# A change to a kernel

A Trainium2 kernel in raw Bass for eight cores. Each change is traced through the code before it is run; then its result is given, and at the end why.

## The inputs

From the reference program:

~~~python
kernel_name = 'mk_early_fusion_embed_d2_tok_img1024_r4_cbd2b0'
~~~

The reference program's inputs, by name, type and shape, before any split over the cores:

~~~text
x: float32 [4, 3, 224, 224]
x_txt: int32 [4, 512]
mask_BS_i1_0: int32 [4, 512]
L0_tok_weight: float32 [256, 768]
L0_tok_class_token: float32 [1, 1, 256]
L0_tok_pos_embedding: float32 [1, 1, 256]
L0_txt_emb: float32 [28, 256]
L0_txt_pca_lookup: float32 [28, 20]
L0_txt_proj_w: float32 [20, 256]
L0_txt_proj_b: float32 [256]
L0_txt_fus_w: float32 [512, 256]
L0_txt_fus_b: float32 [256]
L0_txt_ln_g: float32 [256]
L0_txt_ln_b: float32 [256]
L0_attn_Wqkv: float32 [256, 768]
L0_attn_Wproj: float32 [256, 256]
L0_attn_lambda_q1: float32 [128]
L0_attn_lambda_k1: float32 [128]
L0_attn_lambda_q2: float32 [128]
L0_attn_lambda_k2: float32 [128]
L0_ffn_w_gate: float32 [1024, 256]
L0_ffn_w_up: float32 [1024, 256]
L0_ffn_w_down: float32 [256, 1024]
L1_attn_Wq: float32 [16, 256, 64]
L1_attn_bq: float32 [16, 64]
L1_attn_Wk: float32 [16, 256, 64]
L1_attn_bk: float32 [16, 64]
L1_attn_Wv: float32 [16, 256, 64]
L1_attn_bv: float32 [16, 64]
L1_attn_Wc: float32 [1024, 256]
L1_attn_bc: float32 [256]
L1_ffn_norm1_w: float32 [256]
L1_ffn_w1: float32 [1024, 256]
L1_ffn_act_scale: float32 [1]
L1_ffn_act_bias: float32 [1]
L1_ffn_norm2_w: float32 [1024]
L1_ffn_w2: float32 [256, 1024]
~~~

## The kernel

This version passes the check below. Parts that the changes do not touch are left out, as marked.

~~~python
from contextlib import ExitStack
import concourse.bass as bass
from concourse import mybir
F32 = mybir.dt.float32
BF16 = mybir.dt.bfloat16
F32R = mybir.dt.float32r
I32 = mybir.dt.int32
ALU = mybir.AluOpType
ACT = mybir.ActivationFunctionType
AX = mybir.AxisListType
P = 128
NCORES = 8
# ... lines 13 to 21 left out
NT = -(-T // P)
TP = NT * P
TAIL = T - (NT - 1) * P
TILES = NT
D = 256
DC = D // P
# ... lines 28 to 32 left out
OWN = P // 2
OWN_TAIL = (TAIL + 1) // 2
OWN_T = (NT - 1) * OWN + OWN_TAIL
OTHER_T = T - OWN_T
OWN_TILES = -(-OWN_T // P)
class Kernel:
    def __init__(self, nc, args, out, ctx):
# ... lines 40 to 49 left out
        self.hown = self.sb(ctx, "h_own", [P, OWN_TILES, D], F32)
# ... lines 51 to 79 left out
    def place_parts(self):
        ctx, self.stage = self.ctx, "all_"
        self.wq_parts, self.wk_parts = [[self.sb(ctx, f"{w}_{n}", [P, 2, DC, 2, DK], F32) for n in PARTS] for w in ("wq", "wk")]
        self.perm, self.sel = self.sb(ctx, "perm", [P, 2, P], F32), self.sb(ctx, "sel", [P, OWN], F32)
        self.later = self.sb(ctx, "later", [P, 2, P], BF16)
        self.n1, self.n2, self.sab = self.sb(ctx, "n1", [P, D], F32), self.sb(ctx, "n2", [P, FF], F32), self.sb(ctx, "sab", [P, 2], F32)
    def weight_parts(self, eng, m, s_upper, before, s_rest):
        both = ((self.wq, self.wq_parts), (self.wk, self.wk_parts))
        for w, parts in both:
            upper_part(eng, parts[0][:, m % 2, :, :, :], w[:, :, 2 * m:2 * m + 2, :]).then_inc(s_upper, 1)
        eng.wait_ge(s_upper, before + 2)
        for w, parts in both:
            rest_part(eng, parts[1][:, m % 2, :, :, :], w[:, :, 2 * m:2 * m + 2, :], parts[0][:, m % 2, :, :, :]).then_inc(s_rest, 1)
# ... lines 93 to 125 left out
WEIGHTS = ["L0_tok_weight", "L0_ffn_w_gate", "L0_ffn_w_up", "L0_ffn_w_down", "L1_ffn_w1", "L1_ffn_w2"]
# ... lines 127 to 166 left out
        q, kk, both = slice(0, 4), slice(4, 5), slice(0, 5)
# ... lines 168 to 185 left out
class Front:
    def __init__(self, k, heads, ctx):
        k.stage = "front_"
        rows = [k.a[n].shape[0] // P for n in WEIGHTS]
        cols = [k.a[n].shape[1] for n in WEIGHTS]
        self.rows, self.cols = rows, cols
        self.x = k.sb(ctx, "x", [P, HALF * PATCH], F32)
        self.w = [k.sb(ctx, f"w{i}", [P, rows[i], cols[i]], F32) for i in range(6)]
        self.tern = [k.sb(ctx, f"tern{i}", [P, rows[i], cols[i] + (P // 2 - PX_BLOCK if i == TOK else 0)], BF16) for i in range(6)]
# ... lines 195 to 205 left out
def stage_embed(k, front):
# ... lines 207 to 210 left out
    with ExitStack() as ctx:
# ... lines 212 to 262 left out
        s_len, s_rlen, s_fp, s_fu, s_own = sem("window_lengths"), sem("lengths_inverted"), sem("fused_pe"), sem("fused_ready"), sem("own_part")
# ... lines 264 to 268 left out
        with nc.Block() as block:
# ... lines 270 to 288 left out
            def _(pool):
# ... lines 290 to 312 left out
                pool.tensor_scalar(one_pass(oh[:, LEAD:LEAD + TXT]), ids[:, :], io_f[:, 0:1], None, ALU.is_equal).then_inc(s_tx, 1)
# ... lines 314 to 318 left out
                pool.tensor_tensor(one_pass(win[:, LEAD:LEAD + TXT]), mk[:, :], moh[:, 2:TXT + 2], ALU.add).then_inc(s_win, 1)
# ... lines 320 to 328 left out
            def _(act):
# ... lines 330 to 347 left out
                act.activation(embT[:, :, :], ps_tab[:, 0:DC * VOC].rearrange("p (c v) -> p c v", c=DC), ACT.Copy).then_inc(s_tbl, 1)
                act.activation(projT[:, :, :], ps_tab[:, 64:64 + DC * 20].rearrange("p (c v) -> p c v", c=DC), ACT.Copy).then_inc(s_tbl, 1)
                act.activation(pcaT[:, :], ps_tab[0:20, 128:128 + VOC], ACT.Copy).then_inc(s_tbl, 1)
# ... lines 351 to 354 left out
                act.activation(pp[:, :], ps_o[0:20, 0, 0:D], ACT.Copy).then_inc(s_tbl, 1)
# ... lines 356 to 358 left out
                act.activation(one_pass(tab1[0][:, :]), ps_o[0:VOC, 1, 0:D], ACT.Copy).then_inc(s_tbl, 1)
                act.wait_ge(s_trt, 4)
                act.activation(one_pass(tab2[0][:, :]), ps_tab[0:VOC, 0:D], ACT.Copy).then_inc(s_tbl, 1)
                def tok_out(g):
                    act.wait_ge(s_tr, g + 1)
                    act.activation(tokT[:, 4 * g:4 * g + 4, :], ps_t[:, g % 2, :].rearrange("p (a c) -> p a c", c=D), ACT.Copy).then_inc(s_ev, 1)
                for g in range(2):
                    tok_out(g)
                for t in range(NX):
                    act.wait_ge(s_fp, t + 1)
                    act.activation(fused[:, t, :], ps_o[:, t % 2, 0:D], ACT.Copy).then_inc(s_own, 1)
# ... lines 370 to 376 left out
            def _(dve):
# ... lines 378 to 418 left out
                for n, (tab, made) in enumerate(((tab1, ps_o[0:VOC, 1, 0:D]), (tab2, ps_tab[0:VOC, 0:D]))):
                    dve.wait_ge(s_tbl, 5 + n)
                    rest_part(dve, tab[1][:, :], made, tab[0][:, :]).then_inc(s_tbr, 1)
# ... lines 422 to 429 left out
                for t in range(NX):
                    dve.wait_ge(s_own, t + 1)
# ... lines 432 to 468 left out
            def _(pe):
# ... lines 470 to 518 left out
                def text(t):
                    if t >= 2:
                        pe.wait_ge(s_fu, t - 1)
                    for words, tab, cols in ((oh, tab1, slice(0, D)), (win, tab2, slice(D, 2 * D))):
                        for n, part in enumerate(tab):
                            last = pe.matmul(ps_o[:, t % 2, cols], one_pass(words[:, P * t:P * (t + 1)]), one_pass(part[:, :]), start=(n == 0), stop=(n == 1))
# ... lines 525 to 550 left out
def weight_unit(dve, k, front, which, ps_sum, s_tot, s_unit):
    lo, hi = which[0], which[-1] + 1
    dve.wait_ge(s_tot, 1)
    for i in which:
        dve.tensor_scalar(k.unit[:, i:i + 1], ps_sum[:, i:i + 1], 1.0 / (front.rows[i] * P * front.cols[i]), QEPS,
# ... lines 556 to 596 left out
PIECES = sorted(((j, q, n, B_AT[u] + c) for u, t in enumerate(B_TILES) for j, q, n, c in t), key=lambda x: (x[1] >= 512, x[0]))
# ... lines 598 to 607 left out
def stage_qkv(k, front):
# ... lines 609 to 611 left out
    with ExitStack() as ctx:
# ... lines 613 to 616 left out
        xn, xT, o = sb("xn", [P, TILES, D]), sb("xT", [P, 2, D]), sb("o", [P, TILES, 768])
# ... lines 618 to 623 left out
        s_xn, s_tr, s_xT, s_mm, s_oq, s_okv = sem("normed"), sem("turned"), sem("xT_ready"), sem("projected"), sem("q_out"), sem("kv_out")
# ... lines 625 to 637 left out
        with nc.Block() as block:
# ... lines 639 to 680 left out
            def _(act):
                norm_root(act, k, TILES, mv, sd, s_st, s_sd)
                def x_out(t):
# ... lines 684 to 686 left out
                    act.activation(xT[:, t % 2, :], ps_x[:, t % 2, 0:D], ACT.Copy).then_inc(s_xT, 1)
# ... lines 688 to 691 left out
                def weights_out(n):
                    act.wait_ge(s_wt, n + 1)
                    act.activation(jobs[n][2], ps_w[:, n % 2, :], ACT.Copy).then_inc(s_wev[0], 1)
# ... lines 695 to 697 left out
                for t in range(TILES):
# ... lines 699 to 701 left out
                    act.activation(o[:, t, 0:512], ps_q[:, t % 2, :], ACT.Copy).then_inc(s_oq, 1)
# ... lines 703 to 707 left out
            def _(pe):
                pe.matmul(ps_sum[:, FFN_WEIGHTS[0]:6], k.onesf[:, :], front.asum[:, FFN_WEIGHTS[0]:6], start=True, stop=True).then_inc(s_tot, 1)
                pe.wait_ge(front.s_wqkv, 16)
                def turn(t):
                    pe.wait_ge(s_xn, t + 1)
                    if t >= 2:
                        pe.wait_ge(s_xT, t - 1)
# ... lines 715 to 717 left out
                def project(t):
                    pe.wait_ge(s_xT, t + 1)
# ... lines 720 to 724 left out
                    for c in range(DC):
                        pe.matmul(ps_q[:, t % 2, :], xT[:, t % 2, c * P:(c + 1) * P], wqkv[:, c, 0:512], start=(c == 0), stop=(c == DC - 1))
                    for c in range(DC):
                        last = pe.matmul(ps_kv[:, t % 2, 0:256], xT[:, t % 2, c * P:(c + 1) * P], wqkv[:, c, 512:768], start=(c == 0), stop=(c == DC - 1))
# ... lines 729 to 744 left out
def stage_heads(k, front):
    nc, a = k.nc, k.a
    k.stage = "heads_"
    with ExitStack() as ctx:
# ... lines 749 to 779 left out
        with nc.Block() as block:
# ... lines 781 to 788 left out
            def _(pool):
# ... lines 790 to 801 left out
                def period(g):
                    s = g % 2
                    if 1 <= g <= NG:
                        pool.wait_ge(s_exp, 20 * g)
                        for piece in DIAGONAL:
                            _, _, cols, at = PIECES[piece]
                            block = e[:, 1 - s, :, at:at + min(P, cols)]
                            pool.affine_select(out=block, in_=block, compare_op=ALU.is_ge, fill=0.0, base=0,
                                               pattern=[[0, QH], [1, min(P, cols)]], channel_multiplier=-1).then_inc(s_sel, 1)
# ... lines 811 to 823 left out
            def _(act):
                def q_out(n, r):
                    act.wait_ge(s_Q, n + 1)
                    act.activation(qT[0:96, r, :], psQ[0:96, 0:TP], ACT.Copy).then_inc(s_qT, 1)
                def m_out(n, r):
                    act.wait_ge(s_M, n + 1)
                    act.activation(qT[96:98, r, 0:T + 1], psMb[96:98, 0:T + 1], ACT.Copy).then_inc(s_mT, 1)
# ... lines 831 to 854 left out
            def _(dve):
# ... lines 856 to 875 left out
                def maxima(n, s, between):
                    if n == 0:
                        dve.wait_ge(front.s_mask, 2)
                    for u, tile in enumerate(A_TILES):
                        dve.wait_ge(s_A, AU * n + u + 1)
                        for i, k0, cols, at in tile:
                            rows, bank = Q_ROWS[i], (AU * n + u) % 3
                            scores, far = psA[0:rows, bank, at:at + cols], mpart[0:rows, s, i % 2:i % 2 + 1]
                            if k0 + cols < Q_END[i]:
                                last = dve.tensor_reduce(far, scores, AX.X, ALU.max, negate=True)
                            else:
# ... lines 887 to 889 left out
                                last = dve.tensor_tensor_reduce(masked[0:rows, M_AT[i]:M_AT[i] + cols], scores, mask[0:rows, end - cols:end], -1.0, far if k0 else 3e38,
# ... lines 891 to 950 left out
            def _(pe):
# ... lines 952 to 971 left out
                def a_tile(n, r, s, u):
# ... lines 973 to 977 left out
                    for i, k0, cols, at in A_TILES[u]:
                        rows = Q_ROWS[i]
                        last = pe.matmul(psA[0:rows, bank, at:at + cols], qT[0:96, r, Q_AT[i]:Q_AT[i] + rows], kT[0:96, s, k0:k0 + cols],
                                         start=True, stop=True)
                    last.then_inc(s_A, 1)
                def scores_b(n, r, s, u):
# ... lines 984 to 987 left out
                    for j, q0, cols, at in B_TILES[u]:
                        last = pe.matmul(psB[:, (r + u) % 2, at:at + cols], kT[:, s, j * P:(j + 1) * P], qT[:, r, q0:q0 + cols],
                                         start=True, stop=True)
                    last.then_inc(s_B, 1)
                def pv(g, s, piece):
                    j, q0, cols, at = PIECES[piece]
# ... lines 994 to 998 left out
                    if q0 == j * P:
                        pe.wait_ge(s_sel, NT * g + DIAGONAL.index(piece) + 1)
                    bank, c0 = q0 // 512, q0 % 512
                    final = piece == len(PIECES) - 1 or PIECES[piece + 1][1] // 512 != bank
                    for r in range(QH):
                        last = pe.matmul(psO[32 * r:32 * r + 32, bank, c0:c0 + cols], v[:, s, j, :], e[:, s, r, at:at + cols],
# ... lines 1005 to 1060 left out
def stage_proj(k):
    nc, a = k.nc, k.a
    k.stage = "proj_"
    with ExitStack() as ctx:
# ... lines 1065 to 1073 left out
        s_T, s_aT, s_Y, s_yT = sem("turned"), [sem(f"aT_ready{c}") for c in range(DC)], sem("projected"), [sem(f"yT_ready{c}") for c in range(DC)]
# ... lines 1075 to 1080 left out
        with nc.Block() as block:
# ... lines 1082 to 1101 left out
            def _(dve):
                def slot_masks():
# ... lines 1104 to 1106 left out
                    dve.tensor_scalar(k.perm[:, :, :], k.slot_row[:, :, :], row_f[:, 0:1], None, ALU.is_equal).then_inc(s_perm, 1)
                    for n in range(2):
                        dve.tensor_scalar(k.later[:, n, :], k.slot_row[:, n, :], k.slot_col[:, n:n + 1], NEG, ALU.is_lt, ALU.mult).then_inc(s_later, 1)
                    dve.memset(k.sel[:, :], 0.0).then_inc(s_later, 1)
                    dve.wait_ge(s_later, 3)
                    dve.wait_ge(s_perm, 1)
                    dve.tensor_copy(k.sel[:, 0:OWN_TAIL], k.perm[:, 1, 0:OWN_TAIL]).then_inc(s_perm, 1)
# ... lines 1114 to 1128 left out
            def _(act):
                act.wait_ge(s_T, 1)
                act.activation(aT[:, 0, :].rearrange("p (two n) -> p two n", two=2), psT[:, 0:2, 0:TP // 2], ACT.Copy).then_inc(s_aT[0], 1)
                for c in range(DC):
                    act.wait_ge(s_Y, 2 * c + 2)
                    act.activation(yT[:, c, 512:T], psY[:, 2 * c + 1, 0:T - 512], ACT.Copy).then_inc(s_yT[c], 1)
                for t in range(TILES):
                    act.wait_ge(s_zt, t + 1)
                    act.activation(zT[:, t, :], psT[:, t % 4, 0:D], ACT.Copy).then_inc(s_zT, 1)
# ... lines 1138 to 1140 left out
            def _(pe):
# ... lines 1142 to 1146 left out
                for m in range(DC):
                    for i, (q0, q1) in enumerate(Y_PIECES):
                        for c in range(DC):
                            pe.wait_ge(s_aT[c], 1)
                            last = pe.matmul(psY[:, 2 * m + i, 0:q1 - q0], wp[:, c, m * P:(m + 1) * P], aT[:, c, q0:q1],
# ... lines 1152 to 1174 left out
def stage_ffn(k, second):
    nc, a = k.nc, k.a
    k.stage = "ffn1_" if second else "ffn0_"
    h, TL = (k.hown, OWN_TILES) if second else (k.h, TILES)
    with ExitStack() as ctx:
# ... lines 1180 to 1187 left out
        xT = sb("xT", [P, 2, D], BF16)
# ... lines 1189 to 1209 left out
        s_xh, s_ss, s_xr, s_xq = sem("normed"), sem("squares"), sem("rounded"), sem("xq_ready")
        s_magic = sem("magic")
        s_xt, s_xT, s_G, s_sg, s_hm = sem("x_turned"), sem("xT_ready"), sem("products"), sem("gate_ready"), sem("hidden_ready")
# ... lines 1213 to 1217 left out
        with nc.Block() as block:
# ... lines 1219 to 1226 left out
            def _(dve):
# ... lines 1228 to 1272 left out
                def rounded(t):
                    if t == 0 or not second and t < TL:
                        dve.tensor_scalar(xh[:, t, :], xh[:, t, :], inv[:, t:t + 1], MAGIC, ALU.mult, ALU.add).then_inc(s_xr if t else s_x0, 1)
# ... lines 1276 to 1278 left out
                def hidden(t, s):
                    for half in range(2):
                        cols = slice(512 * half, 512 * half + 512)
                        if second:
# ... lines 1283 to 1285 left out
                            dve.scalar_tensor_tensor(out=v0[:, s, cols], in0=sg[:, half, :], scalar=sab[:, 0:1], in1=sg[:, half, :],
                                                     op0=ALU.mult, op1=ALU.mult).then_inc(s_v0, 1)
                            dve.wait_ge(s_v0, 2 * t + half + 1)
                            dve.scalar_tensor_tensor(out=hm[:, s, cols], in0=v0[:, s, cols], scalar=sab[:, 1:2], in1=n2[:, cols],
                                                     op0=ALU.add, op1=ALU.mult).then_inc(s_hm, 1)
                        else:
                            dve.wait_ge(s_sg, 2 * t + half + 1)
                            dve.wait_ge(s_G, 2 * t + half + 1)
                            dve.tensor_tensor(hm[:, s, cols], sg[:, half, :], psU[:, half, :], ALU.mult).then_inc(s_hm, 1)
# ... lines 1295 to 1319 left out
                def last_hidden():
# ... lines 1321 to 1323 left out
                    for half in range(2):
                        cols = slice(512 * half, 512 * half + 512)
                        dve.wait_ge(s_hr, n + half + 1)
                        dve.tensor_scalar(hq[:, n % 2, cols], hr[:, n % 2, cols], -MAGIC, None, ALU.add).then_inc(s_hq, 1)
# ... lines 1328 to 1357 left out
            def _(act):
                magic = uc[:, 1:2]
                def round_up(b):
                    act.wait_ge(s_magic, 1)
                    act.wait_ge(s_sm, 1 + 9 * (b + 1))
                    for t in range(1, TL):
                        act.activation(xh[:, t, :], xh[:, t, :], ACT.Identity, bias=magic, scale=inv[:, t:t + 1]).then_inc(s_xr, 1)
                func = ACT.Relu if second else ACT.Silu
                def x_out(t, s):
# ... lines 1367 to 1369 left out
                    act.activation(xT[:, s, :], psX[:, 0:D], ACT.Copy).then_inc(s_xT, 1)
# ... lines 1371 to 1382 left out
                def rounding(t, s):
# ... lines 1384 to 1386 left out
                    for cols in HALVES if t == LAST else (slice(0, FF),):
                        act.activation(hr[:, s, cols], hm[:, s, cols], ACT.Identity, bias=magic[:, 0:1], scale=col[:, s, 6:7]).then_inc(s_hr, 1)
                def h_out(t, s):
                    if t < LAST:
                        act.wait_ge(s_ht, t + 1)
                        act.activation(hT[:, s, :], psH[:, :], ACT.Copy).then_inc(s_hT, 1)
                        return
                    for half, ps_ in enumerate((psH, psX)):
                        act.wait_ge(s_ht, t + half + 1)
                        act.activation(hT[:, s, HALVES[half]], ps_[:, 0:512], ACT.Copy).then_inc(s_hT, 1)
# ... lines 1397 to 1435 left out
            def _(pool):
# ... lines 1437 to 1439 left out
                def token_out(t):
                    if t < TL:
                        pool.wait_ge(s_xr, t)
# ... lines 1443 to 1455 left out
            def _(pe):
                def turn_x(t, s):
                    pe.wait_ge(s_xq, t + 1)
                    pe.wait_ge(s_xT, t)
# ... lines 1460 to 1462 left out
                def up(t, s):
                    pe.wait_ge(s_xT, t + 1)
                    for half in range(2):
# ... lines 1466 to 1469 left out
                        for w_, ps_ in ((firstT, psG), (upT, psU)):
                            if w_ is None:
                                continue
                            for c in range(DC):
                                last = pe.matmul(ps_[:, (2 * t + half) % G_BANKS, :], xT[:, s, c * P:(c + 1) * P], w_[:, c, 512 * half:512 * half + 512],
# ... lines 1475 to 1515 left out
PARTS = ("upper", "rest")
def one_pass(x):
    return x.bitcast(F32R)
def upper_part(eng, out, x):
    return eng.tensor_copy(one_pass(out), x)
def rest_part(eng, out, x, upper):
    return eng.tensor_tensor(one_pass(out), x, upper, ALU.subtract)
PAIRS = 8
DK = 64
KW = [T - P * j for j in range(NT)]
K_ROWS = [P] * (NT - 1) + [TAIL]
Q_OWN = [OWN_T - OWN * j for j in range(NT)]
SLOTS = [(OWN, OWN)] * (NT - 1) + [(OWN_TAIL, TAIL - OWN_TAIL)]
BANK = 512
ORDER = "S0 q V0 V1 S1 k S2 S3 K v S4 V2 S5 V3 V4 V5 R W".split()
FIRST_ORDER = "S0 q S1 k S2 S3 K S4 S5 v R".split()
LAST_ORDER = "S0 u V0 S1 V1 V2 S2 S3 W L0 V3 V4 V5 L1 S4 L2 L3 S5 W+ L4 L5 W++".split()
def period_steps(it):
    if it in (0, PAIRS - 1):
        return FIRST_ORDER if it == 0 else LAST_ORDER
    return [what for what in ORDER if what != "v" or it < PAIRS - 2]
S_BANK = [(0, 2), (0, 2), (0, 1), (2, 3), (0, 1), (2, 3)]
S_FREE = [0, 2, 3, 4, 6, 8]
NQ = 2 * OWN_T
SPLIT_PIECES = [((0, OWN_T + 1), (OWN_T + 1, NQ - OWN_T - 1)),
                ((OWN, Q_OWN[1] + 1), (OWN_T + OWN - 1, Q_OWN[1] + 1))]
MASKS = [((0, 0, OWN), (OWN_T, OWN, 1), (OWN_T + 1, OWN + 1, OWN - 1)),
         ((0, 0, OWN), (Q_OWN[1], None, 1), (Q_OWN[1] + 1, None, 1), (Q_OWN[1] + 2, OWN, OWN))]
MASKS += [((0, 0, n0), (Q_OWN[j], n0, n1)) for j, (n0, n1) in enumerate(SLOTS) if j >= len(MASKS)]
WIDTH = [KW[j] + 2 * (j == 1) for j in range(NT)]
K_AT = [sum(WIDTH[:j]) for j in range(NT)]
E_AT = [sum(Q_OWN[:j]) for j in range(NT)]
E_COLS = max(E_AT[j] + WIDTH[j] for j in range(NT))
SPLIT_KEYS = len(SPLIT_PIECES) * P
assert all(n % 2 == 0 and q0 % 2 == 0 for pieces in SPLIT_PIECES for q0, n in pieces)
def scores_at(j):
    return BANK - SPLIT_PIECES[j][0][1] if j < len(SPLIT_PIECES) else 0
def stage_attn1(k, heads):
    nc, a = k.nc, k.a
    k.stage = "attn1_"
    with ExitStack() as ctx:
        sb = lambda n, s, t=F32: k.sb(ctx, n, s, t)
        sem = lambda n: k.sem(ctx, n)
        rstd = sb("rstd", [P, TILES])
        xn = k.att
        HALF_T = OWN_T + OWN_T % 2
        room = heads.raw[:, :, :, :, :].rearrange("p g c t d -> p (g c t d)")
        xT = room[:, 0:DC * TP].rearrange("p (c n) -> p c n", c=DC)
        q = room[:, DC * TP:DC * TP + 2 * NQ].rearrange("p (s n) -> p s n", s=2)
        kk = room[:, DC * TP + 2 * NQ:DC * TP + 2 * NQ + 2 * T].rearrange("p (s n) -> p s n", s=2)
        q_parts, k_parts = [sb(f"q_{n}", [P, 2, NQ]) for n in PARTS], [sb(f"k_{n}", [P, 2, SPLIT_KEYS]) for n in PARTS]
        mask, masked = sb("mask", [P, sum(WIDTH)], BF16), sb("masked_scores", [P, 4, WIDTH[0]])
        x_parts = [sb(f"xT_{n}", [P, DC, TP]) for n in PARTS]
        wq_parts, wk_parts = k.wq_parts, k.wk_parts
        wv, wc, bq, bk, bv, bc = k.wv, k.wc, k.bq, k.bk, k.bv, k.bc
        perm, sel, later = k.perm, k.sel, k.later
        v, vp = sb("v", [P, 2, NT, P]), sb("vp", [P, 2, NT, DK])
        vl = xn[:, 0:NT // 2, :].rearrange("p a n -> p (a n)").rearrange("p (hh t d) -> p hh t d", hh=2, d=DK)
        negm, sums, rs = sb("negm", [P, 2, 12]), sb("sums", [P, 2, 12]), sb("rs", [P, 2, 12])
        e = sb("e", [P, 2, 2, E_COLS])
        hT = sb("hT", [P, 2, OWN_TILES * P])
        psS = k.ps(ctx, "psS", [P, 4 * BANK], F32)
        psO = k.ps(ctx, "psO", [P, BANK], F32)
        psP = k.ps(ctx, "psP", [P, 2 * BANK], F32)
        psL = k.ps(ctx, "psL", [P, BANK], F32)
        s_rcl, s_vl, s_pvl = sem("last_recips"), sem("last_vp_ready"), sem("last_pv")
        s_rs, s_init, s_mask = sem("rstd"), sem("constants"), sem("mask_ready")
        s_wu, s_wr, s_xu, s_xr, s_qu, s_qr, s_ku, s_kr = [sem(n) for n in ("w_upper_ready", "w_rest_ready", "xT_upper_ready", "xT_rest_ready",
                                                                  "q_upper_ready", "q_rest_ready", "k_upper_ready", "k_rest_ready")]
        s_xn, s_tr, s_xT, s_pick, s_own = sem("normed"), sem("turned"), sem("xT_ready"), sem("own_picked"), sem("own_copied")
        s_q, s_k, s_v, s_qo, s_ko, s_vo = sem("q_made"), sem("k_made"), sem("v_made"), sem("q_out"), sem("k_out"), sem("v_out")
        s_S, s_max, s_exp, s_rcp, s_vp = sem("scores"), sem("maxima"), sem("exps"), sem("recips"), sem("vp_ready")
        s_pv, s_hT, s_W, s_h = sem("pv"), sem("hT_ready"), sem("out_projected"), sem("h_added")
        def has(it, what):
            of = it + 1 if what in ("q", "k", "K", "v") else it - 1 if what[0] == "V" else of_out(it, what) if what[0] == "W" else it
            return 0 <= of < PAIRS
        def of_out(it, what):
            return it - 2 + what.count("+")
        def steps():
            for it in range(-1, PAIRS):
                for what in period_steps(it):
# ... lines 1597 to 1602 stand in the diff
            @block.sync
            def _(sp):
                k.load_ffn1(sp)
            @block.gpsimd
            def _(pool):
                pool.memset(hT[:, :, OWN_T:OWN_TILES * P], 0.0).then_inc(s_init, 1)
                pool.memset(sums[:, :, :], 1.0).then_inc(s_init, 1)
                pool.memset(rs[:, :, :], 0.0).then_inc(s_init, 1)
                pool.memset(mask[:, :], 0.0).then_inc(s_init, 1)
                pool.wait_ge(s_init, 4)
                for j in range(NT):
                    for a0, c0, n in MASKS[j]:
                        n = min(n, WIDTH[j] - a0)
                        part = mask[:, K_AT[j] + a0:K_AT[j] + a0 + n]
                        if c0 is None:
                            pool.memset(part, NEG).then_inc(s_mask, 1)
                        else:
                            pool.tensor_copy(part, k.later[:, j // (NT - 1), c0:c0 + n]).then_inc(s_mask, 1)
                def rests(m):
                    s = m % 2
                    if m:
                        pool.wait_ge(s_qu, m + 1)
                        rest_part(pool, q_parts[1][:, s, :], q[:, s, :], q_parts[0][:, s, :]).then_inc(s_qr, 1)
                    pool.wait_ge(s_ku, m + 1)
                    rest_part(pool, k_parts[1][:, s, :], kk[:, s, 0:SPLIT_KEYS], k_parts[0][:, s, :]).then_inc(s_kr, 1)
                rests(0)
                pool.wait_ge(s_own, 1)
                pool.tensor_tensor(k.hown[:, :, :], k.hown[:, :, :], bc[:, :].unsqueeze(1).to_broadcast([P, OWN_TILES, D]), ALU.add).then_inc(s_h, 1)
                for m in range(PAIRS - 1):
                    s = m % 2
                    rests(m + 1)
                    if m + 2 < PAIRS:
                        pool.wait_ge(s_k, m + 1)
                        k.weight_parts(pool, m + 2, s_wu, 2 * m, s_wr)
                    pool.wait_ge(s_vo, m + 1)
                    pool.wait_ge(s_rcp, m + 1)
                    if m >= 1:
                        pool.wait_ge(s_pv, m)
                    for hh in range(2):
                        ins = pool.tensor_tensor(vp[:, hh, :, :], v[:, s, :, hh * DK:(hh + 1) * DK],
                                                 rs[:, s, :].rearrange("p (j two) -> p two j", two=2)[:, hh, :].unsqueeze(2).to_broadcast([P, NT, DK]),
                                                 ALU.mult)
                    ins.then_inc(s_vp, 1)
                s = (PAIRS - 1) % 2
                pool.wait_ge(s_vo, PAIRS)
                for j in range(NT):
                    pool.wait_ge(s_rcl, j + 1)
                    pool.tensor_tensor(vl[:, :, j, :], v[:, s, j, :].rearrange("p (hh d) -> p hh d", hh=2),
                                       rs[:, s, 2 * j:2 * j + 2].unsqueeze(2).to_broadcast([P, 2, DK]), ALU.mult).then_inc(s_vl, 1)
            @block.scalar
# ... lines 1653 to 1660 stand in the diff
                    if what[0] == "S":
                        j = int(what[1])
                        rows, w = K_ROWS[j], WIDTH[j]
                        for hh in range(2):
                            u = 2 * j + hh
                            act.wait_ge(s_max, 12 * it + u + 1)
                            if j == 0 and hh == 0 and it >= 2:
                                act.wait_ge(s_pv, it - 1)
                            if j > 0:
                                act.wait_ge(s_exp, 12 * it + u - 1)
                            act.activation(e[0:rows, s, hh, E_AT[j]:E_AT[j] + w], masked[0:rows, u % 4, 0:w], ACT.Exp,
                                           bias=negm[0:rows, s, u:u + 1], scale=-1.0, accum_out=sums[0:rows, s, u:u + 1]).then_inc(s_exp, 1)
                    elif what == "k":
                        m = it + 1
                        act.wait_ge(s_k, m + 1)
                        made = psP[:, made_at:made_at + T] if m else psS[:, 2 * BANK + made_at:2 * BANK + made_at + T]
                        act.activation(kk[:, 1 - s, :], made, ACT.Identity, bias=bk[:, m:m + 1]).then_inc(s_ko, 1)
                    elif what == "V5":
                        act.wait_ge(s_pv, it)
                        if it >= 3:
                            act.wait_ge(s_W, it - 2)
                        act.activation(hT[:, 1 - s, 0:OWN_T], psO[:, 0:OWN_T], ACT.Copy).then_inc(s_hT, 1)
                    elif what == "L5":
                        act.wait_ge(s_pvl, 1)
                        act.wait_ge(s_W, it - 1)
                        act.activation(hT[:, s, 0:OWN_T], psL[:, 0:OWN_T], ACT.Copy).then_inc(s_hT, 1)
            @block.vector
            def _(dve):
                dve.reciprocal(rstd[:, :], k.sd[:, :]).then_inc(s_rs, 1)
                dve.wait_ge(s_rs, 1)
                for t in range(TILES):
# ... lines 1692 to 1703 stand in the diff
                    s = it % 2
                    o = 1 - s
                    m = it + 1
                    if what[0] == "S":
                        j = int(what[1])
                        rows, w = K_ROWS[j], WIDTH[j]
                        for hh in range(2):
                            u, b0 = 2 * j + hh, BANK * S_BANK[j][hh] + scores_at(j)
                            dve.wait_ge(s_S, 6 * it + j + 1)
                            if 12 * it + u >= 4:
                                dve.wait_ge(s_exp, 12 * it + u - 3)
                            dve.tensor_tensor_reduce(masked[0:rows, u % 4, 0:w], psS[0:rows, b0:b0 + w], mask[0:rows, K_AT[j]:K_AT[j] + w], -1.0, 3e38,
                                                     ALU.add, ALU.min, negm[0:rows, s, u:u + 1]).then_inc(s_max, 1)
                    elif what == "q":
                        dve.wait_ge(s_q, m + 1)
                        full = (NT - 1) * OWN
                        out = q[:, o, 0:2 * OWN_T].rearrange("p (two n) -> p two n", two=2)
                        dve.tensor_scalar(out[:, :, 0:full].rearrange("p two (c n) -> p two c n", n=OWN),
                                          psP[:, made_at:made_at + 2 * full].rearrange("p (c two n) -> p two c n", two=2, n=OWN),
                                          bq[:, m:m + 1], DK ** -0.5, ALU.add, ALU.mult)
                        dve.tensor_scalar(out[:, :, full:OWN_T], psP[:, made_at + 2 * full:made_at + 2 * OWN_T].rearrange("p (two n) -> p two n", two=2),
                                          bq[:, m:m + 1], DK ** -0.5, ALU.add, ALU.mult).then_inc(s_qo, 1)
                    elif what == "k":
                        dve.wait_ge(s_qo, m + 1)
                        upper_part(dve, q_parts[0][:, o, :], q[:, o, :]).then_inc(s_qu, 1)
                        if m == 0:
# ... lines 1730 to 1735 stand in the diff
                        if what == "u":
                            m = it
                        dve.wait_ge(s_v, m + 1)
                        if m >= 2:
                            dve.wait_ge(s_vp, m - 1)
                        dve.tensor_tensor(v[:, m % 2, :, :], psP[:, 0:TP].rearrange("p (c n) -> p c n", n=P),
                                          bv[:, m * P:(m + 1) * P].unsqueeze(1).to_broadcast([P, NT, P]), ALU.add).then_inc(s_vo, 1)
                    elif what == "R":
                        dve.wait_ge(s_exp, 12 * it + 12)
                        if it >= 2:
                            dve.wait_ge(s_vp, it - 1)
                        dve.reciprocal(rs[:, s, :], sums[:, s, :]).then_inc(s_rcp, 1)
                    elif what[0] == "L":
                        j = int(what[1])
                        dve.wait_ge(s_exp, 12 * it + 2 * j + 2)
                        if j == 0:
                            dve.wait_ge(s_vp, it - 1)
                        dve.reciprocal(rs[:, s, 2 * j:2 * j + 2], sums[:, s, 2 * j:2 * j + 2]).then_inc(s_rcl, 1)
                    elif what[0] == "W":
                        p = of_out(it, what)
                        dve.wait_ge(s_W, p + 1)
                        dve.wait_ge(s_h, p + 1)
                        dve.tensor_tensor(k.hown[:, :, :], k.hown[:, :, :], psP[:, 0:OWN_TILES * D].rearrange("p (c n) -> p c n", n=D), ALU.add).then_inc(s_h, 1)
            @block.tensor
            def _(pe):
                for t in range(TILES):
# ... lines 1762 to 1778 stand in the diff
                        pe.wait_ge(s_kr, it + 1)
                        if it == 0:
                            pe.wait_ge(s_own, 1)
                    if 12 * it + S_FREE[j] > 0:
                        pe.wait_ge(s_max, 12 * it + S_FREE[j])
                    rows, keys = K_ROWS[j], slice(j * P, j * P + K_ROWS[j])
                    dims = [slice(DK * hh, DK * hh + DK) for hh in range(2)]
                    at = [BANK * S_BANK[j][hh] + scores_at(j) for hh in range(2)]
                    if j < len(SPLIT_PIECES):
                        for b, (q0, n) in enumerate(SPLIT_PIECES[j]):
                            for i, (ki, qi) in enumerate(TERMS):
                                for hh in range(2):
                                    a0 = at[hh] + b * SPLIT_PIECES[j][0][1]
                                    last = pe.matmul(psS[:, a0:a0 + n], one_pass(k_parts[ki][dims[hh], s, keys]), one_pass(q_parts[qi][dims[hh], s, q0:q0 + n]),
                                                     start=(i == 0), stop=(i == len(TERMS) - 1))
                    else:
                        for hh in range(2):
                            last = pe.matmul(psS[0:rows, at[hh]:at[hh] + 2 * Q_OWN[j]], kk[dims[hh], s, keys],
                                             q[dims[hh], s, :].rearrange("p (two n) -> p two n", two=2)[:, :, OWN * j:OWN_T], start=True, stop=True)
                    last.then_inc(s_S, 1)
                def project(it, s, what):
                    m = it if what == "u" else it + 1
                    if what == "u":
                        pe.wait_ge(s_h, m - 1)
                        pe.wait_ge(s_ko, m + 1)
                    elif what == "q":
                        if has(it - 1, "W"):
                            pe.wait_ge(s_h, it - 1)
                        elif m >= 1:
                            pe.wait_ge(s_vo, m)
                    elif what == "k":
                        if m:
                            pe.wait_ge(s_qo, m + 1)
                    elif m:
                        pe.wait_ge(s_ko, m + 1)
                    else:
                        pe.wait_ge(s_qo, 1)
                    ps = psS[:, 2 * BANK:] if what == "k" and m == 0 else psP
                    if what in "qk":
                        w_parts = wq_parts if what == "q" else wk_parts
                        if m >= 2:
# ... lines 1820 to 1825 stand in the diff
                        last.then_inc(s_q if what == "q" else s_k, 1)
                    else:
                        for t in range(NT):
                            for c in range(DC):
                                last = pe.matmul(psP[:, t * P:(t + 1) * P], xT[:, c, t * P:(t + 1) * P], w_pair(wv, c, m),
                                                 start=(c == 0), stop=(c == DC - 1))
                        last.then_inc(s_v, 1)
                def pv(it, s, j):
                    if j == 0:
                        pe.wait_ge(s_vp, it)
                        if it >= 2:
                            pe.wait_ge(s_hT, it - 1)
                    rows = K_ROWS[j]
                    for hh in range(2):
                        last = pe.matmul(psO[DK * hh:DK * hh + DK, OWN * j:OWN_T], vp[0:rows, hh, j, :], e[0:rows, s, hh, E_AT[j]:E_AT[j] + Q_OWN[j]],
                                         start=(j == 0), stop=(j == NT - 1))
                    if j == NT - 1:
                        last.then_inc(s_pv, 1)
                def last_pv(s, j):
                    pe.wait_ge(s_vl, j + 1)
                    rows = K_ROWS[j]
                    for hh in range(2):
                        last = pe.matmul(psL[DK * hh:DK * hh + DK, OWN * j:OWN_T], vl[0:rows, hh, j, :], e[0:rows, s, hh, E_AT[j]:E_AT[j] + Q_OWN[j]],
                                         start=(j == 0), stop=(j == NT - 1))
                    if j == NT - 1:
                        last.then_inc(s_pvl, 1)
                def out(it, p):
                    pe.wait_ge(s_hT, p + 1)
                    if it < PAIRS - 2:
                        pe.wait_ge(s_vo, it + 2)
                    elif it == PAIRS - 2:
                        pe.wait_ge(s_ko, it + 2)
                    else:
                        pe.wait_ge(s_vo, PAIRS)
                        pe.wait_ge(s_h, p + 1)
                    for c in range(OWN_TILES):
                        last = pe.matmul(psP[:, c * D:(c + 1) * D], hT[:, p % 2, c * P:(c + 1) * P], wc[:, p, :], start=True, stop=True)
                    last.then_inc(s_W, 1)
                for it, what in steps():
                    s = it % 2
                    if what[0] == "S":
# ... lines 1867 to 1872 stand in the diff
                        last_pv(s, int(what[1]))
                    elif what[0] == "W":
                        out(it, of_out(it, what))
def early_fusion_kernel(nc, args, out):
    with ExitStack() as ctx:
        k = Kernel(nc, args, out, ctx)
        heads = RawHeads(k, ctx)
        with ExitStack() as first:
            front = Front(k, heads, first)
            stage_embed(k, front)
            stage_qkv(k, front)
        k.place_attn1()
        stage_heads(k, heads)
        k.clear_semaphores()
        k.place_parts()
        stage_proj(k)
        stage_ffn0(k)
        stage_attn1(k, heads)
        stage_ffn1(k)
PER_BATCH = ("x", "x_txt", "mask_BS_i1_0")
def slot_positions(parity):
    import numpy as _np
    own, other = _np.arange(parity, P, 2), _np.arange(1 - parity, P, 2)
    last = [t for t in own if t < TAIL] + [TAIL - 1] * parity + [t for t in other if t < TAIL - parity]
    nowhere = [2 * P] * (P - TAIL)
    return _np.array([list(own) + list(other), list(last) + nowhere], dtype=_np.float32)
def kernel(**inputs):
    import numpy as _np
    import concourse.bacc as _bacc
    from concourse import mybir as _mybir
    from concourse.bass_utils import run_bass_kernel_spmd as _run
    nc = _bacc.Bacc("TRN2", target_bir_lowering=False, num_devices=1)
    arrays = [{} for _ in range(NCORES)]
    args = {}
    inputs["slot_positions"] = None
    for name, value in inputs.items():
        for core in range(NCORES):
            if name == "slot_positions":
                a = slot_positions(core % 2)
            elif name in PER_BATCH:
                a = _np.ascontiguousarray(value[core // 2:core // 2 + 1])
            else:
                a = _np.ascontiguousarray(value)
            arrays[core][f"in_{name}"] = a
        args[name] = nc.dram_tensor(f"in_{name}", a.shape, _mybir.dt.from_np(a.dtype), kind="ExternalInput").ap()
    out = nc.dram_tensor("out_0", (OWN_TILES * P, D), F32, kind="ExternalOutput").ap()
    early_fusion_kernel(nc, args, out)
    r = _run(nc, arrays, core_ids=list(range(NCORES)))
    joined = _np.empty((BATCH, T, D), dtype=_np.float32)
    for core in range(NCORES):
        parity = core % 2
        rows = joined[core // 2, parity::2]
        rows[:, :] = r.results[core]["out_0"][0:rows.shape[0]]
    return joined
~~~

## The check

Each version is built for the chip and then run in the instruction-level simulator with its race detector on. The run must end, and the outputs must be finite and agree with the reference within bounds. A version can fail by a data race, a semaphore race, a deadlock, NaN or inf, wrong values, a read of memory that it has not written, or a refusal by the build. The simulator fills memory that was never written with NaN and refuses most reads of bytes that still belong to an earlier tile. The race detector takes semaphore waits and drains, with what follows from them, as order. Queue order serves between TensorE's matmuls and transposes, except in the row-tile case below; on another engine it does not order a compute instruction's write after an earlier compute instruction's read, whatever the distance. It also counts as data races, when nothing orders them, two engines on one PSUM bank and 32-partition quadrant, reads included; two matmuls from different row tiles of one tiling mode into one bank and quadrant; and two Pool instructions in which different Q7 cores both read or both write the same 16 partitions, the cores being counted from each operand's start partition. A wait on an engine's compute instruction covers its earlier compute instructions. Most reads of SBUF or PSUM bytes last written under another tensor's name are refused, padding included.

## Change 1, to the kernel above

~~~diff
--- before.py
+++ after.py
@@ -1597,6 +1597,8 @@
                     if has(it, what):
                         yield it, what
         made_at = BANK - HALF_T
+        def turned(t):
+            return psS[:, t % 4 * BANK:t % 4 * BANK + D].rearrange("p (c n) -> p c n", c=DC)
         def w_pair(w, c, m):
             return w[:, c, 2 * m:2 * m + 2, :].rearrange("p h d -> p (h d)")
         with nc.Block() as block:
@@ -1653,8 +1655,8 @@
             def _(act):
                 for t in range(TILES):
                     act.wait_ge(s_tr, t + 1)
-                    act.activation(xT[:, :, t * P:(t + 1) * P],
-                                   psS[:, t % 4 * BANK:t % 4 * BANK + D].rearrange("p (c n) -> p c n", c=DC), ACT.Copy).then_inc(s_xT, 1)
+                    act.activation(one_pass(x_parts[0][:, :, t * P:(t + 1) * P]), turned(t), ACT.Copy).then_inc(s_xu, 1)
+                    act.activation(xT[:, :, t * P:(t + 1) * P], turned(t), ACT.Copy).then_inc(s_xT, 1)
                 act.wait_ge(s_init, 4)
                 for it, what in steps():
                     s = it % 2
@@ -1692,12 +1694,8 @@
                     dve.tensor_scalar(xn[:, t, :], k.h[:, t, :], k.mv[:, t, 0:1], rstd[:, t:t + 1], ALU.subtract, ALU.mult).then_inc(s_xn, 1)
                 for t in range(TILES):
                     cols = slice(t * P, (t + 1) * P)
-                    dve.wait_ge(s_xT, t + 1)
-                    upper_part(dve, x_parts[0][:, :, cols], xT[:, :, cols]).then_inc(s_xu, 1)
                     dve.wait_ge(s_xu, t + 1)
-                    rest_part(dve, x_parts[1][:, :, cols], xT[:, :, cols], x_parts[0][:, :, cols]).then_inc(s_xr, 1)
-                dve.wait_ge(s_pick, 1)
-                dve.tensor_copy(k.hown[:, :, :], psS[:, 0:OWN_TILES * D].rearrange("p (c n) -> p c n", n=D)).then_inc(s_own, 1)
+                    rest_part(dve, x_parts[1][:, :, cols], turned(t), x_parts[0][:, :, cols]).then_inc(s_xr, 1)
                 dve.wait_ge(s_init, 4)
                 dve.wait_ge(s_mask, sum(len(parts) for parts in MASKS))
                 for it, what in steps():
@@ -1730,6 +1728,9 @@
                             dve.wait_ge(s_qu, 1)
                             rest_part(dve, q_parts[1][:, o, :], q[:, o, :], q_parts[0][:, o, :]).then_inc(s_qr, 1)
                     elif what == "K":
+                        if m == 0:
+                            dve.wait_ge(s_pick, 1)
+                            dve.tensor_copy(k.hown[:, :, :], psS[:, 0:OWN_TILES * D].rearrange("p (c n) -> p c n", n=D)).then_inc(s_own, 1)
                         dve.wait_ge(s_ko, m + 1)
                         upper_part(dve, k_parts[0][:, o, :], kk[:, o, 0:SPLIT_KEYS]).then_inc(s_ku, 1)
                     elif what in ("v", "u"):
@@ -1762,17 +1763,18 @@
                     pe.wait_ge(s_xn, t + 1)
                     if t >= 4:
                         pe.wait_ge(s_xT, t - 3)
+                        pe.wait_ge(s_xr, t - 3)
                     order = perm[:, t // (NT - 1), :]
                     for c in range(DC):
                         last = pe.matmul(psS[:, t % 4 * BANK + c * P:t % 4 * BANK + (c + 1) * P], xn[:, t, c * P:(c + 1) * P], order, start=True, stop=True)
                     last.then_inc(s_tr, 1)
-                pe.wait_ge(s_xT, TILES)
-                for t in range(TILES):
-                    chosen = sel[:, :] if t == NT - 1 else perm[:, 0, 0:OWN]
-                    last = pe.matmul(psS[OWN * (t % 2):OWN * (t % 2) + OWN, t // 2 * D:t // 2 * D + D], chosen, k.h[:, t, :], start=True, stop=True)
-                last.then_inc(s_pick, 1)
                 pe.wait_ge(s_init, 4)
-                pe.wait_ge(s_xr, TILES)
+                def pick():
+                    pe.wait_ge(s_xT, TILES)
+                    for t in range(TILES):
+                        chosen = sel[:, :] if t == NT - 1 else perm[:, 0, 0:OWN]
+                        last = pe.matmul(psS[OWN * (t % 2):OWN * (t % 2) + OWN, t // 2 * D:t // 2 * D + D], chosen, k.h[:, t, :], start=True, stop=True)
+                    last.then_inc(s_pick, 1)
                 def scores(it, s, j):
                     if j == 0:
                         pe.wait_ge(s_qr, it + 1)
@@ -1820,6 +1822,9 @@
                             pe.wait_ge(s_wr, 2 * m - 2)
                         terms = [(w_parts[wi], x_parts[xi], c) for wi, xi in TERMS for c in range(DC)]
                         for q0, n in ((0, HALF_T), (HALF_T, NQ - HALF_T)):
+                            if m == 0:
+                                pe.wait_ge(s_xr, TILES if q0 else -(-HALF_T // P) + (what == "k"))
+                                pe.wait_ge(s_xT, TILES if q0 else -(-HALF_T // P) + (what == "k"))
                             for i, (w_, x_, c) in enumerate(terms):
                                 last = pe.matmul(ps[:, made_at + q0:made_at + q0 + n], one_pass(w_[:, m % 2, c, :, :].rearrange("p h d -> p (h d)")), one_pass(x_[:, c, q0:q0 + n]),
                                                  start=(i == 0), stop=(i == len(terms) - 1))
@@ -1867,6 +1872,8 @@
                         scores(it, s, int(what[1]))
                     elif what in ("q", "k", "v", "u"):
                         project(it, 1 - s, what)
+                        if what == "k" and it < 0:
+                            pick()
                     elif what[0] == "V":
                         pv(it, 1 - s, int(what[1]))
                     elif what[0] == "L":
~~~

### Trace

1. The hunks, in order.
   - Hunk 1 adds `turned(t)`, a view of `psS` bank `t % 4`, columns 0 to D-1.
   - Hunk 2 (ACT) replaces one copy per tile by two. The first writes `x_parts[0]` and increments `s_xu`. The second writes `xT` and increments `s_xT`.
   - Hunk 3 (DVE) drops the `s_xT` wait and `upper_part`. `rest_part` now reads `turned(t)` in PSUM. The `s_pick` wait and the `hown` copy leave this place.
   - Hunk 4 (DVE) puts the `hown` copy into step "K" for m == 0.
   - Hunk 5 (PE) adds an `s_xr` wait for t >= 4, turns the picking into `pick()`, and drops the `s_xr` TILES wait.
   - Hunk 6 (PE) adds `s_xr` and `s_xT` waits before each projection piece when m == 0.
   - Hunk 7 (PE) calls `pick()` after "k" of it = -1.

2. Sizes. The orders name S0 to S5, so NT = TILES = 6. T then lies in 641..768, OWN_T about 321..384 and OWN_TILES = 3. HALF_T is OWN_T rounded up to even, so `-(-HALF_T // P)` is 3. `psS` spans four 2 KiB banks, 0 to 3. Tiles 0..5 use banks 0, 1, 2, 3, 0, 1.

3. Hunk 1 and operand legality. `turned(t)` is [P, 2, 128] fp32 inside one bank, the same shape as the `xT` and `x_parts` slices. The ACT output is `one_pass(...)`, a 4-byte type in SBUF, and `stage_embed` already has ACT writing such outputs. `rest_part` takes one input from PSUM (`turned(t)`) and one from SBUF (`x_parts[0]`). The Trainium skill's PSUM page allows a VectorE instruction at most one PSUM tensor input, so this is legal.

4. Hunk 2, who writes what is read. `x_parts[0]` for tile t is written by ACT with `.then_inc(s_xu, 1)`. DVE waits `s_xu, t + 1` before `rest_part`, so its SBUF input is complete. The PSUM bytes come from PE: ACT waits `s_tr, t + 1`, and DVE inherits that order through `s_xu`. Data order holds.

5. Hunks 2 and 3, question: can ACT and DVE be on one PSUM bank together?
   - At t = 0, ACT runs copy A0 (bank 0 to `x_parts[0]`, `s_xu` = 1) and then copy B0 (bank 0 to `xT`, `s_xT` = 1).
   - DVE passes `dve.wait_ge(s_xu, 1)` when A0 completes and starts `rest_part`, reading bank 0 on all 128 partitions.
   - ACT has no wait between A0 and B0, so B0 reads bank 0 on the same partitions.
   - DVE's old `dve.wait_ge(s_xT, t + 1)` is gone, and nothing makes B0 wait for `s_xr`.
   - Neither access is ordered before the other, so the pair B0 and rest 0 is open.
   - The skill's PSUM page counts two engines on one bank and quadrant as a collision even when both read; the check does too.

6. The same at later tiles. At t = 3, A3 raises `s_xu` to 4, then B3 and rest 3 both read bank 3. At t = 5, A5 raises `s_xu` to 6, then B5 and rest 5 both read bank 1. Could a later wait save a pair? Before tile 4, PE waits `s_xT, 1` and `s_xr, 1`, which orders both readers of tile 0 before PE's write, but not the readers against each other. All six tiles are affected.

7. Hunk 5, bank reuse. For t = 4, PE waits `s_xT` >= 1 and `s_xr` >= 1. For t = 5 it waits for 2 of each. Both readers of banks 0 and 1 finish before the overwrite, and A(t) precedes B(t) on ACT, so `s_xT` covers A too. This closes.

8. Hunk 6, first projections. At it = -1, "q" writes `psP`. Its piece 0 needs x columns below HALF_T <= 384, which is tiles 0 to 2, and waits for 3 of each semaphore. Piece 1 waits for 6. "k" writes `psS` from column 2 * 512 + 512 - HALF_T, which is bank 2. It waits for 4 under `+ (what == "k")`, more than enough for tile 2. Its second piece goes to bank 3 after the waits for 6. As "q" on the same PE queue already passed 6, these hold. The upper halves are covered since each `s_xr` increment follows `s_xu`. This closes.

9. Hunks 4 and 7, the picking. `pick()` writes `psS` columns 0 to 767, banks 0 and 1, whose last readers B4, B5, rest 4 and rest 5 are done by the waits for 6. Meanwhile ACT's "k" copy reads banks 2 and 3, so the banks are disjoint. DVE at "K", m = 0 waits `s_pick, 1`, then copies and increments `s_own`. PE's S0 at it = 0 still waits `s_own, 1`. Pool adds to `hown` only after `s_own, 1`.

10. Deadlock question. In the prologue PE issues q, k, pick, v. DVE follows q, k, K, v, and its new wait needs only `pick()`, which precedes PE's "v". PE's "v" waits `s_qo, 1`, made by DVE at "q". The "k" project with m = 0 has no `s_qo` wait. Pool's `rests(0)` waits `s_ku, 1`, raised after the copy. No cycle appears.

11. Weighing. The picking, the bank reuse by PE and the early projections close on their waits. What remains is steps 5 and 6: ACT's second read of `turned(t)` and DVE's `rest_part` read of the same bank and all its quadrants, released by the same first copy. That pair is unordered on every schedule and is met at tile 0. The forecast is a data race reported as a PSUM bank conflict.

Verdict before the run: it fails with a data race (chance of passing: 3 in 100).

### Result

The version failed with a data race.

~~~text
PsumBankConflict: PSUM bank conflict (core 0): DVE READ(attn1_psS) and the earlier Activation READ(attn1_psS) both use PSUM bank 0, partitions 0-31, and nothing orders them: the earlier instruction is Activation instruction #333 and engine DVE is only synchronized with Activation instructions through #332.
Prior Instruction I-5303 : ACT Activation out=[dt.float32@raw_raw_set:[[4608, 128], [768, 2], [1, 128]]] in=[dt.float32@attn1_psS_set:[[2048, 128], [1, 256]], 0, 1, 0] func=ActivationFunctionType.Copy  update:S[attn1_xT_ready]++1
Current Instruction I-5647 : DVE TensorTensor wait:S[attn1_xT_upper_ready]>=1 out=[dt.float32r@attn1_xT_rest_set:[[1536, 128], [768, 2], [1, 128]]] in=[dt.float32@attn1_psS_set:[[2048, 128], [1, 256]], dt.float32@attn1_xT_upper_set:[[1536, 128], [768, 2], [1, 128]]] op=AluOpType.subtract  update:S[attn1_xT_rest_ready]++1
~~~

## Trying a fix

Step 5 found this fault. Activation #333, I-5303, is its copy B0, updating `attn1_xT_ready`; DVE I-5647 is rest 0, released by `attn1_xT_upper_ready` >= 1, hence synchronized only through #332. The repair can order both bank 0 reads; a DVE wait on `s_xT` does so for every tile.

~~~diff
--- before.py
+++ after.py
@@ -1696,4 +1696,5 @@
                     cols = slice(t * P, (t + 1) * P)
                     dve.wait_ge(s_xu, t + 1)
+                    dve.wait_ge(s_xT, t + 1)
                     rest_part(dve, x_parts[1][:, :, cols], turned(t), x_parts[0][:, :, cols]).then_inc(s_xr, 1)
                 dve.wait_ge(s_init, 4)
~~~

With `s_xT` at t + 1, both ACT copies of tile t are finished before `rest_part` reads that bank. ACT's next copy uses another bank, and before tiles 4 and 5 PE waits for both readers. In this loop ACT waits only for PE's `s_tr`, and before tiles 4 and 5 PE needs DVE's `rest_part` only of tiles 0 and 1, so no cycle arises. The remaining risk is a hidden fault in the moved `pick()` or the early projections, whose waits closed in steps 7 to 10. Chance of passing: 91 in 100.

The patched version passed the check.

The run confirms that the added `s_xT` wait removes the conflict and that the check finds no second fault; the patched version was not run on a chip. The patch cures the fault and keeps `rest_part` reading PSUM. It gives up the overlap of ACT's `xT` copy with DVE's subtract of the same tile. The kept `s_xu` wait is redundant, since `s_xT` covers ACT's earlier copy. Alternatively, ACT's second copy could wait for `s_xr` at `t + 1`; that version was not run.

## Why change 1 failed

The deciding rule of the check is that two engines' accesses to one PSUM bank and quadrant conflict when nothing orders them, reads included. The first kernel's DVE split read `xT` and `x_parts[0]` in SBUF, leaving ACT as the only reader of the turned tile.

A chip could be harmed too if the two reads overlap in time: in the overlapping streams measured on the Trainium skill's PSUM page, ScalarE-read with VectorE-read raised `PSUM_COLLISION` on 20/20 executes, and colliding readers mostly got wrong data. Neither version of this kernel was run on a chip.

The trace in hindsight. Step 5 decided it and holds. The message's stride of 768 confirms TP and so the six tiles, which step 2 inferred from the order strings while the lines giving T are left out. The patched version keeps the moved `pick()` and the early projection waits, which supports steps 8 to 10 in the simulator only. Step 7's `s_xr` guard stays needed, because DVE still reads the banks that PE reuses for tiles 4 and 5. The conflicts at the later tiles, step 6, follow from the code; the failing run reported only bank 0.

To carry over. When a change makes a second engine read a PSUM tile directly, check that every access of the first engine to that bank and quadrant, reads included, is ordered against the new read. Either the new reader's wait covers the access, or the access waits for the new read. A wait on the instruction that made the SBUF operand does not cover a later access of the same engine.
